# A change to a kernel

A Trainium2 kernel in raw Bass. Each change is traced through the code before it is run; then its result is given, and at the end why.

## The kernel

This version passes the check below. Parts that the changes do not touch are left out, as marked.

~~~python
import math
import concourse.bass as bass
from concourse import mybir
from contextlib import ExitStack
P = 128
BATCH, S, D = 8, 256, 128
NB = 2
TURNS = BATCH // NB
NT = NB * S // P
T = NT * P
H, DH = 16, 8
X_PARTS = (0, 0, 1, 1, 0, 2)
Y_PARTS = (0, 1, 0, 1, 2, 0)
NSEG = len(X_PARTS)
# ... lines 15 to 21 left out
E0, F0 = 8, 512
NC0 = F0 // P
N0 = NC0 * (E0 + 1)
RING = 3
# ... lines 26 to 29 left out
H3, E3, HD3, I3 = 8, 16, 16, 64
KS3 = NSEG * HD3
NEP = E3 * I3 // P
N3 = 2 * NEP
# ... lines 34 to 37 left out
NEG = -1.0e30
# ... lines 39 to 42 left out
    order = []
# ... lines 44 to 54 left out
    while any(t is not None for t in due):
# ... lines 56 to 76 left out
class Chain:
    def __init__(self, eng, sem):
        self.eng, self.sem, self.n = eng, sem, 0
    def __call__(self, ins):
        self.n += 1
        ins.then_inc(self.sem, 1)
        self.eng.wait_ge(self.sem, self.n)
# ... lines 84 to 88 left out
def flamingo(nc, A, out, turns=TURNS):
    f32, bf16, i32, u32 = mybir.dt.float32, mybir.dt.bfloat16, mybir.dt.int32, mybir.dt.uint32
    ALU, ACT, AX = mybir.AluOpType, mybir.ActivationFunctionType, mybir.AxisListType
    order = steps(turns)
    ctx = ExitStack()
    with ctx:
        def sb(name, shape, dt=f32):
            return ctx.enter_context(nc.sbuf_tensor(name, shape, dt))
        W = {}
# ... lines 98 to 100 left out
        ring = sb("l0_ring", [P, RING, 2, F0])
# ... lines 102 to 106 left out
        l0_exp_bo = sb("l0_exp_bo", [E0, P])
# ... lines 108 to 120 left out
        xT = [sb(f"xT{s}", [P, T]) for s in range(2)]
        cT = [sb(f"cT{s}", [P, T]) for s in range(2)]
# ... lines 123 to 127 left out
        m1 = sb("m1", [P, NT, S], i32)
        bfull = sb("bfull", [P, NT, S])
        b1q = sb("b1q", [P, 2, NT, S], bf16)
        qS = sb("qS", [P, NK, T], bf16)
        kS = sb("kS", [P, NK, T], bf16)
        kf = sb("kf", [P, T])
        qp = sb("qp", [P, 3, T], bf16)
        kp = sb("kp", [P, 3, T], bf16)
# ... lines 136 to 138 left out
        nmT = sb("nmT", [P, T], bf16)
        rc = sb("rc", [P, NT, H])
        att = sb("att", [P, NT, D])
        attT = sb("attT", [P, T])
        qf = attT
        pT = sb("pT", [P, NPB, 2 * T])
        oT = sb("oT", [P, 4, T])
# ... lines 146 to 153 left out
        hT = sb("hT", [P, 2, NC0, T])
        hid3 = hT[:].rearrange("p a c k -> p (a c) k")
        ex = sb("ex", [P, 4, T])
        rl = sb("rl", [P, 4, T])
# ... lines 158 to 172 left out
        qhT = kb[:, NT * F0:].rearrange("p (t c k) -> p t c k", t=NT, c=NC0)
        gates = sb("gates", [P, 32, E3])
        gb = gates[:].rearrange("p r e -> p (r e)").bitcast(bf16)
        qx = gb[:, 0:T].rearrange("p (t d) -> p t d", t=NT)
        qxT = gb[:, T:2 * T]
# ... lines 178 to 180 left out
        GT = rl[:, 3, :]
        part3 = rl[:, 0:2, :]
        sums3 = rl[:, 2:4, :]
        gate3 = sb("gate3", [P, 4, T])
        qp3 = gate3[:].rearrange("p n k -> p (n k)").bitcast(bf16)[:, 0:3 * T].rearrange("p (n k) -> p n k", n=3)
        qh3 = acc[:].rearrange("p t d -> p (t d)")
        rest3 = lg
        st3 = ex[:].rearrange("p j k -> p (j k)").bitcast(bf16).rearrange("p (h k) -> p h k", h=H3)
        gate_rows = nc.dram_tensor("f3_gate_rows", [P, T], f32).ap()
        homes = {"hT": hT[:].rearrange("p a c k -> p (a c k)"), "qP": qS[:].rearrange("p j k -> p (j k)").bitcast(f32),
                 "kP": kS[:].rearrange("p j k -> p (j k)").bitcast(f32), "rl": rl[:].rearrange("p a k -> p (a k)"),
                 "m1": m1[:].rearrange("p t k -> p (t k)").bitcast(f32), "ex": ex[:].rearrange("p a k -> p (a k)"),
                 "y": lg, "vfree": bfull[:].rearrange("p t k -> p (t k)"), "pT": pT[:].rearrange("p n k -> p (n k)"),
# ... lines 194 to 200 left out
        wo_sum = homes["oT"][:, F0:F0 + (E0 + 1) * P].rearrange("p (e d) -> p e d", d=P)
# ... lines 202 to 205 left out
        def sem(name):
            if name not in sems:
                sems[name] = ctx.enter_context(nc.semaphore(name))
            return sems[name]
# ... lines 210 to 222 left out
        def before(job, kind):
            jobs = [pair[kind] for pair in order if pair[kind] is not None]
            n = jobs.index(job)
            return jobs[n - 1] if n else None
        def attention_over(eng, job):
            last = before(job, 0)
            if last is not None:
                eng.wait_ge(*of("x_done", last[0], 8, 2 * last[1] + 1))
        def experts_over(eng, job):
# ... lines 232 to 237 stand in the diff
            eng.wait_ge(set_up, 5)
        block = ctx.enter_context(nc.Block())
        @block.gpsimd
        def _(pool):
            step = Chain(pool, sem("pool_step"))
            step(pool.memset(mhalf[:], -0.5))
            for row in (32, 96):
                step(pool.memset(kS[row:row + 32, :, :], 1.0))
            step(pool.memset(vA[:], 0.0))
            step(pool.memset(vA[:, :, :, DH:DH + 1], 1.0))
            pool.wait_ge(sem("setup_loaded"), 16 * len(SETUP_WEIGHTS))
            wo = [W["l0_wo"][:, e, :] for e in range(E0)] + [W["l0_wo8"]]
            for e in range(E0 + 1):
                part = [wo[e][:, fc * P:(fc + 1) * P] for fc in range(NC0)]
                step(pool.tensor_tensor(wo_sum[:, e, :], part[0], part[1], ALU.add))
                for fc in range(2, NC0):
                    step(pool.tensor_tensor(wo_sum[:, e, :], wo_sum[:, e, :], part[fc], ALU.add))
            pool.engine_nop().then_inc(sem("wo_sum"), 1)
            for dst, src in ((l2_bias_q, W["mask0_q"]), (l2_bias_k, W["mask0_k"])):
                step(pool.tensor_scalar(dst[:], src, 0.0, NEG, ALU.is_equal, ALU.mult))
            end_setup(pool)
            roots = [0, 0]
            def root(i):
                s = i % 2
# ... lines 262 to 282 stand in the diff
                step(pool.tensor_tensor(kf[:], kf[:], kp[:, 0, :], ALU.subtract))
                step(pool.tensor_copy(kp[:, 1, :], kf[:]))
                pool.tensor_tensor(kp[:, 2, :], kf[:], kp[:, 1, :], ALU.subtract).then_inc(sem("kp"), 1)
            def attention(i, a):
                yield 1.0
                if a == 3:
                    root(i)
                else:
                    attention_over(pool, (i, a))
# ... lines 292 to 300 stand in the diff
                yield 0.0
                if n == 1:
                    root(i)
                    yield 16.0
                    root(i)
                if n == 3:
                    done = 0
                    for k in range(N3):
                        a, ep = divmod(k, NEP)
                        if ep:
                            yield 31.0 + 3.0 * k
                            pool.wait_ge(sem("f3_prod"), N3 * i + k + 1)
                            if done:
                                pool.wait_ge(sem("f3_acc"), (N3 - 2) * i + done)
                            pool.tensor_tensor(sums3[:, a, :], sums3[:, a, :], part3[:, done % 2, :], ALU.add)\
                                .then_inc(sem("f3_acc"), 1)
                            done += 1
            for at, ff in order:
                play(attention(*at) if at else None, experts(*ff) if ff else None)
        @block.tensor
        def _(pe):
            pe.wait_ge(sem("setup_loaded"), 16 * len(SETUP_WEIGHTS))
            for m, (a, b) in enumerate((("l2_a1", "l2_b1"), ("l2_a3", "l2_b3"))):
# ... lines 324 to 338 left out
            for e in range(E0):
                last = pe.matmul(ps[0:E0, 5, 0:P], W["pick"][:, e, :], wo_sum[:, e + 1, :],
                                 start=e == 0, stop=e == E0 - 1)
# ... lines 342 to 350 left out
            def start_attention(i, a):
                attention_over(pe, (i, a))
# ... lines 353 to 361 left out
            def attention(i, a):
# ... lines 363 to 375 left out
                def scores_for_max(sl, n):
                    b, j = divmod(n, NK)
                    bias = {0: [], 1: [b1q[:, 0, 2 * b:2 * b + 2, :], b1q[:, 1, 2 * b:2 * b + 2, :]],
                            2: [l2_bias_q[:]]}[a]
                    for g in range(HP):
                        for k, part in enumerate(bias):
                            pe.matmul(bank(sl + g), ident_b[:], part.rearrange("p t k -> p (t k)"), start=k == 0,
                                      stop=False, skip_group_check=True)
                    for qt in range(2):
                        for g in range(HP):
                            row, at = 64 * g, b * S + qt * P
                            last = pe.matmul(bank(sl + g)[:, qt * S:(qt + 1) * S],
                                             qS[row:row + KS, j, at:at + P],
                                             kS[row:row + KS, j, b * S:(b + 1) * S],
                                             start=not bias, stop=True, skip_group_check=bool(bias))
# ... lines 391 to 397 left out
                def scores_for_exp(sl, v):
                    b, j = divmod(v, NK)
                    if j == 0:
                        pe.wait_ge(sem(f"shift_{b}"), 16 * HP * (m + 1))
                    bias = [l2_bias_k[:]] if a == 2 else []
                    for g in range(HP):
                        for part in bias:
                            pe.matmul(bank(sl + g), ident_b[:], part.rearrange("p t k -> p (t k)"), start=True,
                                      stop=False, skip_group_check=True)
                    for kt in range(2):
                        for g in range(HP):
                            row, at = 64 * g, b * S + kt * P
                            last = pe.matmul(bank(sl + g)[:, kt * S:(kt + 1) * S],
                                             kS[row:row + KX, j, at:at + P],
                                             qS[row:row + KX, j, b * S:(b + 1) * S],
                                             start=not bias, stop=True, skip_group_check=bool(bias))
                    last.then_inc(sem("s2"), 1)
                def values(w):
                    b, jj = divmod(w, NK // 2)
# ... lines 417 to 440 left out
                for name in ("k_stack", "q_stack"):
                    pe.wait_ge(sem(name), 16 * HP * NSEG * (m + 1))
                pe.wait_ge(*upto("vf", m, 1))
                if a == 1:
                    pe.wait_ge(sem("b1q_ready"), i + 1)
# ... lines 446 to 462 left out
                if a:
                    yield END + 3.0
                    pe.wait_ge(*upto("att_part", m, NB))
# ... lines 466 to 523 left out
            def selu_experts(i):
                s, g = i % 2, N0 * i
                def quarter(q):
                    e, t = divmod(q, NT)
                    if t == 0:
                        pe.wait_ge(sem("f0_h"), g + NC0 * (e + 1))
# ... lines 530 to 535 left out
                    last.then_inc(sem("f0_out"), 1)
# ... lines 537 to 539 left out
                for n in range(N0 + 5):
                    yield SLOT_0 * n
                    if n < N0:
                        e, fc = divmod(n, NC0)
                        k = (E0 + 1) * i + e
                        if fc == 0:
                            pe.wait_ge(sem(f"l0_in_{k % RING}"), 16 * (k // RING + 1))
# ... lines 547 to 550 left out
                    if n >= 6:
                        e, part = divmod(n - 6, NC0)
# ... lines 553 to 557 left out
                pe.wait_ge(sem("f0_act"), g + N0)
# ... lines 559 to 649 left out
            def head_experts(i):
# ... lines 651 to 661 left out
                def first(n):
                    k, h = divmod(n, 4)
                    a, ep = divmod(k, NEP)
                    if n == 0:
                        pe.wait_ge(sem("f3_stack"), 16 * NSEG * (i + 1))
                    if n >= 2:
                        pe.wait_ge(sem("f3_mid"), g + n - 1)
                    pe.matmul(bank(5 + n % 2), w1s[:, ep * P:(ep + 1) * P], st3[0:KS3, 4 * a + h, :],
                              start=True, stop=True).then_inc(sem("f3_in"), 1)
                def second(k):
                    pe.wait_ge(sem("f3_mid"), g + 4 * k + 4)
                    if k:
                        pe.wait_ge(sem("f3_prod"), N3 * i + k)
                    else:
                        pe.wait_ge(sem("f3_gT"), i + 1)
# ... lines 677 to 688 left out
                for k in range(N3):
                    yield 30.0 + 3.0 * k
                    second(k)
                    for n in range(4 * (k + 2), min(4 * (k + 3), 4 * N3)):
                        yield 30.5 + 3.0 * k + 0.6 * (n % 4)
                        first(n)
                yield 33.0 + 3.0 * N3
                pe.wait_ge(sem("f3_acc"), (N3 - 2) * (i + 1))
# ... lines 697 to 706 left out
        def _(act):
# ... lines 708 to 717 left out
            def attention(i, a):
# ... lines 719 to 724 left out
                if a == 1:
                    ins = act.activation(kf[:], bank(0), ACT.Identity, bias=W["l1_bk"][:])
# ... lines 727 to 738 left out
                if a == 1:
                    ins = act.activation(qf[:], bank(3), ACT.Identity, bias=q_bias[:], scale=SC)
# ... lines 741 to 748 left out
                for k, (kind, v) in enumerate(slots):
# ... lines 750 to 774 left out
            def class_attention(i):
# ... lines 776 to 783 left out
                yield 17.0
                act.wait_ge(sem("l3_max"), i + 1)
                for t in range(NT):
                    act.activation(ex3[:, t, :], bank(t // 2)[:, (t % 2) * S:(t % 2 + 1) * S], ACT.Exp,
                                   bias=colsa[:, 0, t:t + 1], accum_out=colsa[:, 1, t:t + 1])\
                       .then_inc(sem("l3_exp"), 1)
                yield 26.0
                act.wait_ge(sem("l3_pT_ps"), 2 * i + 1)
                act.activation(pT[:, 1, 0:T], bank(2), ACT.Copy).then_inc(sem("l3_pT_act"), 1)
                yield END + 14.0
# ... lines 794 to 807 stand in the diff
            def bit_layer(i):
                yield 7.0
                act.wait_ge(sem("f1_qxT_ps"), i + 1)
                act.activation(qxT, bank(7).bitcast(bf16)[:, 0:T], ACT.Copy).then_inc(sem("f1_qxT"), 1)
                yield 12.0
                for t in range(NT):
                    act.wait_ge(sem("f1_y"), NT * i + t + 1)
                    act.activation(hh[:, t, :], hT[:, 0, t, :], ACT.Gelu).then_inc(sem("f1_gelu"), 1)
                    act.wait_ge(sem("f1_gelu"), NT * i + t + 1)
                    act.activation(hT[:, 1, t, :], hh[:, t, :], ACT.Square, accum_out=cols[:, 0, t:t + 1])\
# ... lines 818 to 823 left out
            def silu_experts(i):
# ... lines 825 to 828 left out
                for n in range(N2):
# ... lines 830 to 833 left out
                    act.activation(ex[:, n % 2, :], bank(5), ACT.Silu,
                                   bias=W["l2_bias1"][:, n:n + 1]).then_inc(sem("f2_silu"), 1)
# ... lines 836 to 838 left out
            def head_experts(i):
                g = 4 * N3 * i
                yield 1.0
                act.wait_ge(sem("f3_h_ps"), i + 1)
                act.activation(qh3, bank(5), ACT.Identity, bias=W["l3_bm"][:]).then_inc(sem("f3_h"), 1)
# ... lines 844 to 846 left out
                for n in range(4 * N3):
                    yield (15.4 + 0.8 * n) if n < 8 else 31.0 + 3.0 * (n // 4 - 2) + 0.6 * (n % 4)
                    act.wait_ge(sem("f3_in"), g + n + 1)
                    if n >= 8:
                        act.wait_ge(sem("f3_out"), N3 * i + n // 4 - 1)
                    ep = (n // 4) % NEP
                    act.activation(hid3[:, n % 8, :], bank(5 + n % 2), ACT.Gelu, bias=W["l3_b1"][:, ep:ep + 1])\
# ... lines 854 to 859 left out
        def _(dve):
            step = Chain(dve, sem("dve_step"))
            dve.wait_ge(sem("setup_loaded"), 16 * len(SETUP_WEIGHTS))
            for n, name in enumerate(("l1_w1", "l1_w2")):
                step(dve.tensor_reduce(wsum[:, n:n + 1], W[name], AX.X, ALU.add, apply_absolute_value=True))
            dve.engine_nop().then_inc(sem("wsum_ready"), 1)
            dve.tensor_scalar(l0_exp_bias[:], W["l0_bi"][:], math.log(ALPHA), None, ALU.add)
            dve.tensor_scalar(q_bias[:], W["l1_bq"][:], SC, None, ALU.mult)
            w = W["l3_w1"]
            step(dve.tensor_copy(w1s[:], w))
            step(dve.scalar_tensor_tensor(w, w1s[:], W["less"][0:KS3, 0:1], w, ALU.mult, ALU.add))
            step(dve.tensor_copy(w1s[:], w))
            step(dve.scalar_tensor_tensor(w, w1s[:], W["less"][0:KS3, 1:2], w, ALU.mult, ALU.add))
            dve.tensor_copy(w1s[:], w)
            dve.tensor_reduce(wo3[:], W["l3_wo"].rearrange("p n d -> p d n"), AX.X, ALU.add)
            for m, name in enumerate(("l2_w1", "l2_w3")):
                dve.wait_ge(sem("lora"), m + 1)
                w = W[name][:].rearrange("p e h -> p (e h)")
                dve.tensor_tensor(w, w, ps[:, 4 * m:4 * m + 4, :].rearrange("p n k -> p (n k)"), ALU.add)\
# ... lines 879 to 881 left out
            dve.tensor_tensor(w, w, ps[:, 0:4, :].rearrange("p n k -> p (n k)"), ALU.add)
            dve.wait_ge(sem("colsum"), 1)
            dve.scalar_tensor_tensor(l0_gate_bo[:], bank(4, P), -LAMBDA * ALPHA, W["l0_gbo"], ALU.mult, ALU.add)
            dve.scalar_tensor_tensor(l0_exp_bo[:], ps[0:E0, 5, 0:P], -LAMBDA * ALPHA, W["l0_ebo"],
                                     ALU.mult, ALU.add)
            dve.wait_ge(sem("wabs"), 1)
            step(dve.tensor_scalar(wmean[:], bank(6, 2), 1.0 / (D * F0), 1e-5, ALU.mult, ALU.max))
            step(dve.reciprocal(wscale[:], wmean[:]))
            for n, (name, dst) in enumerate((("l1_w1", w1q), ("l1_w2", w2q))):
                step(dve.tensor_scalar(W[name], W[name], wscale[:, n:n + 1], -1.0, ALU.mult, ALU.max))
                step(dve.tensor_scalar(W[name], W[name], 1.0, MAGIC, ALU.min, ALU.add))
                step(dve.tensor_scalar(dst[:], W[name], -MAGIC, None, ALU.add))
            dve.wait_ge(sem("tg_ready"), 1)
            dve.tensor_scalar(tgl[:], tg[:, 4:5], LAMBDA, None, ALU.mult)
# ... lines 896 to 901 left out
            def statistics(i, src):
# ... lines 903 to 909 left out
                dve.tensor_scalar(vare[s][:], mv[s][:, :, 1], EPS, None, ALU.add).then_inc(sem(f"var_ready_{s}"), 1)
            def normal(i, src):
                s = i % 2
                root(i)
                for t in range(NT):
                    ins = dve.tensor_scalar(xn[s][:, t, :], src[:, t, :], mv[s][:, t, 0:1], rstd[s][:, t:t + 1],
                                            ALU.subtract, ALU.mult)
                ins.then_inc(sem(f"xn_ready_{s}"), 1)
            def add_to_x(i, n, src, gate):
                s = i % 2
                dve.scalar_tensor_tensor(x[s][:], src, gate, x[s][:], ALU.mult, ALU.add)\
                   .then_inc(sem(f"x_done_{s}"), 1)
                dve.wait_ge(*of("x_done", i, 8, n))
            def add_projected(i, n, banks_, bias, gate, to):
                to = to.rearrange("p (t d) -> p t d", t=NT)
                step(dve.tensor_tensor(to, banks_.rearrange("p (t d) -> p t d", t=NT),
                                       bias[:].unsqueeze(1).to_broadcast([P, NT, D]), ALU.add))
                add_to_x(i, n, to, tg[:, gate:gate + 1])
            def attention(i, a):
# ... lines 929 to 955 left out
                dve.tensor_tensor(qp[:, 2, :], rest_a, qp[:, 1, :], ALU.subtract).then_inc(sem("qp"), 1)
                def maxima(sl, n):
# ... lines 958 to 962 left out
                    if j == NK - 1:
# ... lines 964 to 966 left out
                        dve.scalar_tensor_tensor(parts[:, :, :, 1, :], row, CAP, parts[:, :, :, 0, :], ALU.min,
                                                 ALU.subtract).then_inc(sem("max_parts"), 1)
                def add_bias(sl, v):
# ... lines 970 to 973 left out
                    dve.tensor_tensor(both, both, full, ALU.add).then_inc(sem("biased"), 1)
# ... lines 975 to 988 left out
                for k, (kind, n) in enumerate(slots):
# ... lines 990 to 993 left out
                    if kind == "exp":
                        if a == 1:
                            if n == 0:
                                dve.wait_ge(sem("bfull_ready"), i + 1)
# ... lines 998 to 1005 left out
                if a == 0:
                    dve.wait_ge(*upto("att_part", m, NB))
# ... lines 1008 to 1016 left out
            def class_attention(i):
# ... lines 1018 to 1040 left out
                dve.tensor_copy(pT[:, 1, T:2 * T], bank(3)).then_inc(sem("l3_pT_dve"), 1)
# ... lines 1042 to 1066 left out
            def expert_weights(done, i):
# ... lines 1068 to 1071 left out
                dve.tensor_tensor(gw[:], oh[:, 0], oh[:, 1], ALU.add).then_inc(sem(done), 1)
# ... lines 1073 to 1098 left out
            def selu_experts(i):
                s, g = i % 2, N0 * i
                lgv = lg.rearrange("p (t d) -> p t d", t=NT)
                def gate():
                    dve.wait_ge(sem("f0_out"), g + NT)
                    dve.scalar_tensor_tensor(lgv, bank(7).rearrange("p (t d) -> p t d", t=NT), LAMBDA,
                                             l0_gate_bo[:].unsqueeze(1).to_broadcast([P, NT, D]),
                                             ALU.mult, ALU.add).then_inc(sem("f0_out_read"), NT)
# ... lines 1107 to 1115 left out
                for n in range(N0 + 6):
                    yield SLOT_0 * n + 1.6
                    e, part = divmod(n - 9, NC0)
                    if part == 0 and e == 0:
                        gate()
                    if part == 0 and e >= 1:
                        dve.wait_ge(sem("f0_out"), g + NT * (e + 1))
# ... lines 1123 to 1126 left out
                    if n < N0:
                        e, fc = divmod(n, NC0)
                        dve.wait_ge(sem("f0_act"), g + n + 1)
                        if fc == 0 and e >= 2:
                            dve.wait_ge(sem("f0_out"), g + NT * (e - 1))
                        dve.scalar_tensor_tensor(hT[:, e % 2, fc, :], ex[:, n % 4, :], ALPHA, rl[:, n % 4, :],
                                                 ALU.min, ALU.add).then_inc(sem("f0_h"), 1)
                yield SLOT_0 * (N0 + 8)
                dve.wait_ge(sem("f0_out_read"), g + N0)
# ... lines 1136 to 1138 left out
            def bit_layer(i):
# ... lines 1140 to 1146 left out
                for t in range(NT):
                    yield 10.0 + t
                    dve.wait_ge(sem("f1_h_ps"), NT * i + t + 1)
                    dve.scalar_tensor_tensor(hT[:, 0, t, :], bank(5 + t % 2), cols[:, 6, t:t + 1], W["l1_b1"][:],
                                             ALU.mult, ALU.add).then_inc(sem("f1_y"), 1)
# ... lines 1152 to 1158 left out
                for t in range(NT):
                    ins = dve.scalar_tensor_tensor(y[:, t, :], bank(7)[:, t * P:(t + 1) * P], cols[:, 6, t:t + 1],
                                                   W["l1_b2"][:], ALU.mult, ALU.add)
                step(ins)
                add_to_x(i, 4, y[:], tg[:, 5:6])
            def silu_experts(i):
# ... lines 1165 to 1171 left out
                dve.tensor_tensor(tws[:], mx8[:, 0:NT, 1], mx8[:, 0:NT, 0], ALU.subtract)\
# ... lines 1173 to 1175 left out
                step(dve.tensor_scalar(tws[:], tw[:, :, 1], 1.0, None, ALU.add))
                step(dve.reciprocal(tw[:, :, 0], tws[:]))
                step(dve.tensor_tensor(tw[:, :, 1], tw[:, :, 1], tw[:, :, 0], ALU.mult))
                chosen()
                expert_weights("f2_gate", i)
                for n in range(N2 + 3):
                    yield SLOT_2 * n + 2.0
                    if n < N2:
                        e, hc = divmod(n, NH2)
# ... lines 1185 to 1188 left out
                        dve.scalar_tensor_tensor(hT[:, e % 2, hc, :], bank(6), W["l2_bias3"][:, n:n + 1],
                                                 ex[:, n % 2, :], ALU.add, ALU.mult).then_inc(sem("f2_g"), 1)
# ... lines 1191 to 1200 left out
                step(dve.scalar_tensor_tensor(x[s][:], acc[:], tg[:, 6:7], x[s][:], ALU.mult, ALU.add))
# ... lines 1202 to 1204 left out
            def head_experts(i):
                yield 2.0
                dve.wait_ge(sem("f3_h"), i + 1)
                step(dve.tensor_copy(qp3[:, 0, :], qh3))
                step(dve.tensor_tensor(rest3, qh3, qp3[:, 0, :], ALU.subtract))
                step(dve.tensor_copy(qp3[:, 1, :], rest3))
                step(dve.tensor_tensor(qp3[:, 2, :], rest3, qp3[:, 1, :], ALU.subtract))
                dve.engine_nop().then_inc(sem("f3_parts"), 1)
# ... lines 1213 to 1219 left out
                dve.tensor_tensor(rl[:, 0, :].rearrange("p (r e) -> p r e", e=E3), lgv,
                                  mx8[:, :, 0:1].to_broadcast([P, 32, E3]), ALU.subtract)\
# ... lines 1222 to 1228 left out
                for k in range(2):
                    ins = dve.tensor_tensor(oh16[:, k], W["iota"][:].unsqueeze(1).to_broadcast([P, 32, E3]),
                                            ixf[:, :, k:k + 1].to_broadcast([P, 32, E3]), ALU.is_equal)
                step(ins)
                step(dve.tensor_tensor(oh16[:, 0], oh16[:, 0], oh16[:, 1], ALU.add))
                dve.wait_ge(sem("f3_exp"), i + 1)
                step(dve.tensor_reduce(gsum[:], gates[:], AX.X, ALU.add))
                step(dve.reciprocal(gsum[:], gsum[:]))
                step(dve.tensor_tensor(gates[:], gates[:], oh16[:, 0], ALU.mult))
                raw = gates[:].rearrange("p (n g) (q e) -> p n g q e", g=4, e=2)
                scale = gsum[:].rearrange("p (n g) -> p n g", g=4).unsqueeze(3).to_broadcast([P, 8, 4, NEP])
                for e in range(2):
                    dve.tensor_tensor(gates3[:, :, :, :, e], raw[:, :, :, :, e], scale, ALU.mult)\
# ... lines 1242 to 1244 left out
                dve.tensor_copy(GT, bank(7)).then_inc(sem("f3_gT"), 1)
                done = 0
                for k in range(N3):
                    yield 30.8 + 3.0 * k
                    a, ep = divmod(k, NEP)
                    n = N3 * i + k
                    dve.wait_ge(sem("f3_out"), n + 1)
                    dve.wait_ge(sem(f"f3_gate_in_{k % 4}"), 16 * (n // 4 + 1))
                    if ep and done >= 2:
                        dve.wait_ge(sem("f3_acc"), (N3 - 2) * i + done - 1)
                    to = part3[:, done % 2, :] if ep else sums3[:, a, :]
                    dve.scalar_tensor_tensor(to, bank(7), W["l3_b2"][:, ep:ep + 1], gate3[:, k % 4, :],
                                             ALU.add, ALU.mult).then_inc(sem("f3_prod"), 1)
                    done += ep > 0
                yield 35.0 + 3.0 * N3
                dve.wait_ge(sem("f3_o_ps"), i + 1)
                add_projected(i, 8, bank(5), W["l3_fbo"], 7, lg)
            layers = (selu_experts, bit_layer, silu_experts, head_experts)
            for at, ff in order:
                play((attention(*at) if at[1] < 3 else class_attention(at[0])) if at else None,
                     layers[ff[1]](ff[0]) if ff else None)
        @block.sync
        def _(sp):
            for name in SETUP_WEIGHTS:
                sp.dma_start(W[name] if name in SETUP_ONLY else W[name][:], A[name]).then_inc(sem("setup_loaded"), 16)
            rest = [name for name in WEIGHTS if name not in SETUP_WEIGHTS and name != "l0_wio"]
            for name in rest:
                source = A[name].bitcast(bf16) if WEIGHTS[name][1] == "b" else A[name]
                sp.dma_start(W[name][:], source).then_inc(sem("weights_loaded"), 16)
            spread_rows = gate_rows.rearrange("(k r) t -> k r t", r=8)
# ... lines 1275 to 1285 stand in the diff
                sp.dma_start(cr[:], cv[:, i * NT:(i + 1) * NT, :]).then_inc(sem("ctx_loaded"), 16)
            context_in(0)
# ... lines 1288 to 1294 stand in the diff
            sp.wait_ge(sem("weights_loaded"), 16 * len(rest))
            sp.sem_inc(set_up, 1)
            sp.wait_ge(set_up, 5)
# ... lines 1298 to 1306 stand in the diff
                    sp.wait_ge(*upto("s2", m - 1, 2 * NK))
                for n, part in enumerate(Y_PARTS):
                    for g in range(HP):
                        row = 64 * g + DH * n
                        sp.dma_start(kS[row:row + DH, :, :], kp[64 * g:64 * g + 64, part, :])\
                          .then_inc(sem("k_stack"), 16)
                yield 10.0
                sp.wait_ge(*upto("qp", m, 1))
                for n, part in enumerate(X_PARTS):
                    for g in range(HP):
# ... lines 1317 to 1327 stand in the diff
                        yield times[k] + 1.0
                        sp.wait_ge(*upto("nmT", m, b + 1))
                        for g in range(HP):
                            row = 64 * g + KS
                            sp.dma_start(qS[row:row + 2, :, b * S:(b + 1) * S],
                                         nmT[2 * NK * g:2 * NK * (g + 1), b * S:(b + 1) * S])\
                              .then_inc(sem(f"shift_{b}"), 16)
                if a == 0 and i + 1 < turns:
# ... lines 1336 to 1348 stand in the diff
                    for k, part in enumerate(X_PARTS):
                        sp.dma_start(st3[HD3 * k:HD3 * (k + 1), :, :], qp3[:, part, :]).then_inc(sem("f3_stack"), 16)
                    if i + 2 < turns:
                        x_in(i + 2)
                    yield 26.0
                    sp.wait_ge(sem("f3_stack"), 16 * NSEG * (i + 1))
                    sp.wait_ge(sem("f3_gT"), i + 1)
                    sp.dma_start(gate_rows, GT).then_inc(sem("f3_rows_out"), 16)
                    sp.wait_ge(sem("f3_rows_out"), 16 * (i + 1))
                    for k in range(N3):
                        yield 28.0 if k < 4 else 31.2 + 3.0 * (k - 4)
                        if k >= 4:
                            sp.wait_ge(sem("f3_prod"), N3 * i + k - 3)
                        sp.dma_start(gate3[:, k % 4, :], spread_rows[k].unsqueeze(1).to_broadcast([8, HD3, T]))\
                          .then_inc(sem(f"f3_gate_in_{k % 4}"), 16)
                    yield 36.0 + 3.0 * N3
                    sp.wait_ge(*of("x_done", i, 8, 8))
                    sp.dma_start(ov[:, i * NT:(i + 1) * NT, :], x[i % 2][:]).then_inc(sem(f"stored_{i % 2}"), 16)
                    sp.wait_ge(sem(f"stored_{i % 2}"), 16 * (i // 2 + 1))
                    sp.sem_inc(sem(f"x_free_{i % 2}"), 1)
            for at, ff in order:
                play(attention(*at) if at and at[1] < 3 else None, experts(*ff) if ff else None)
SLOT_0, SLOT_2 = 2.2, 4.2
WEIGHTS = {
    "ident": ([P, P], "f"), "ones": ([P, P], "f"), "pick": ([P, E0, E0], "f"), "iota": ([P, E3], "f"),
    "g": ([P, 8], "f"),
    "l0_wq": ([P, P], "f"), "l0_wk": ([P, P], "f"), "l0_wv": ([P, P], "f"),
# ... lines 1376 to 1379 left out
    "adj_q": ([P, 2, S], "f"), "adj_k": ([P, 2, S], "f"), "mask0_q": ([P, 2, S], "i"), "mask0_k": ([P, 2, S], "i"),
    "l0_wio": ([E0 + 1, P, 2 * F0], "f"), "l0_bi": ([P, (E0 + 1) * NC0], "f"),
    "l0_wo": ([P, E0, F0], "f"), "l0_wo8": ([P, F0], "f"),
    "l0_gbo": ([P, P], "f"), "l0_ebo": ([E0, P], "f"),
# ... lines 1384 to 1395 left out
SETUP_ONLY = {
    "l1_w1": ("m1", 0), "l1_w2": ("m1", F0), "l2_a1": ("hT", 0), "l2_b1": ("hT", E2 * P),
# ... lines 1398 to 1404 left out
def layout(I):
# ... lines 1406 to 1411 left out
    o = {"ident": np.eye(P, dtype=f), "ones": np.ones((P, P), f),
         "pick": np.repeat(np.eye(E0, dtype=f)[None], P, 0), "iota": rows(np.arange(E3, dtype=f))}
# ... lines 1414 to 1416 left out
    for a, (q, k, v) in enumerate((("Wq", "Wk", "Wv"), ("Wq", "Wk", "Wv"), ("wq", "wk", "wv"))):
        for name, w in (("q", q), ("k", k), ("v", v)):
            o[f"l{a}_w{name}"] = I[f"L{a}_xattn_{w}"].T if name == "v" else by_row(I[f"L{a}_xattn_{w}"]).T
    o["l1_wo"], o["l2_wo"] = I["L1_xattn_Wo"].T, I["L2_xattn_wo"].T
    o["l1_bq"], o["l1_bk"] = by_row(I["L1_xattn_bq"]), by_row(I["L1_xattn_bk"])
    o["l1_bv"], o["l1_bo"], o["l2_bo"] = rows(I["L1_xattn_bv"]), rows(I["L1_xattn_bo"]), rows(I["L2_xattn_bo"])
    o["adj_q"], o["adj_k"] = tiles(I["L1_xattn_adj"]), tiles(I["L1_xattn_adj"].T)
    m0 = I["mask_1x1xSxS2_ik0"][0, 0]
    o["mask0_q"], o["mask0_k"] = tiles(m0), tiles(m0.T)
    m1 = I["mask_Bx1xSxS2_ik1"][:, 0]
    o["mask1_q"] = m1.reshape(BATCH * S, S)
    o["mask1_k"] = m1.transpose(0, 2, 1).reshape(BATCH * S, S)
# ... lines 1429 to 1431 left out
    o["l0_bi"] = bi.reshape(-1, P).T
    by_part = wo.reshape(E0 + 1, NC0, P, P).transpose(0, 2, 1, 3).reshape(E0 + 1, P, F0)
    o["l0_wio"] = np.concatenate([wi, by_part], 2)
    o["l0_wo"], o["l0_wo8"] = by_part[0:E0].transpose(1, 0, 2), by_part[E0]
    o["l0_gbo"], o["l0_ebo"] = rows(I["L0_ffn_gate_bo"]), I["L0_ffn_exp_bo"]
    o["l1_w1"], o["l1_b1"] = I["L1_ffn_w1"].T, rows(I["L1_ffn_b1"])
    o["l1_w2"] = I["L1_ffn_w2"].T.reshape(NC0, P, P).transpose(1, 0, 2).reshape(P, F0)
    o["l1_b2"] = rows(I["L1_ffn_b2"])
    o["l2_wg"] = I["L2_ffn_Wg"].T
    for n in "13":
# ... lines 1442 to 1444 left out
        o[f"l2_bias{n}"] = I["L2_ffn_b" + n].reshape(-1, P).T
# ... lines 1446 to 1452 left out
    o["l3_wm"] = I["L3_ffn_Wm"].reshape(P, H3, HD3).transpose(0, 2, 1).reshape(P, P)
    o["l3_bm"] = I["L3_ffn_bm"].reshape(H3, HD3).T.reshape(P, 1)
    emb = np.zeros((HD3, H3, H3, E3), f)
# ... lines 1456 to 1458 left out
    o["l3_w1"] = np.tile(I["L3_ffn_W1"].transpose(1, 0, 2).reshape(HD3, E3 * I3), (NSEG, 1))
    less = np.zeros((P, 2), f)
    for n, part in enumerate(Y_PARTS):
        less[HD3 * n:HD3 * (n + 1), 0:part] = -1.0
    o["less"] = less
    o["l3_b1"] = I["L3_ffn_b1"].reshape(NEP, P).T
    w2 = np.zeros((2, I3, NEP, 2, HD3), f)
# ... lines 1466 to 1468 left out
    b2 = np.broadcast_to(I["L3_ffn_b2"].reshape(NEP, 2, HD3)[None], (4, NEP, 2, HD3))
    o["l3_b2"] = b2.transpose(0, 2, 3, 1).reshape(P, NEP)
    fo = np.broadcast_to(I["L3_ffn_Wo"].reshape(2, 4, 1, HD3, P), (2, 4, 2, HD3, P))
# ... lines 1472 to 1474 left out
def kernel(**inputs):
# ... lines 1476 to 1480 left out
    A = {k: nc.dram_tensor("in_" + k, v.shape, mybir.dt.from_np(v.dtype), kind="ExternalInput").ap()
         for k, v in arrays.items()}
    out = nc.dram_tensor("out_x", (BATCH * S, D), mybir.dt.float32, kind="ExternalOutput").ap()
    flamingo(nc, A, out)
    r = run(nc, [{"in_" + k: v for k, v in arrays.items()}], core_ids=[0])
    return r.results[0]["out_x"].reshape(BATCH, S, D)
~~~

## The check

Each version is built for the chip and then run in the instruction-level simulator with its race detector on. The run must end, and the outputs must be finite and agree with the reference within bounds. A version can fail by a data race, a semaphore race, a deadlock, NaN or inf, wrong values, a read of memory that it has not written, or a refusal by the build. The simulator fills memory that was never written with NaN and refuses most reads of bytes that still belong to an earlier tile. The race detector takes semaphore waits and drains, with what follows from them, as order. Queue order serves between TensorE's matmuls and transposes, except in the row-tile case below; on another engine it does not order a compute instruction's write after an earlier compute instruction's read, whatever the distance. It also counts as data races, when nothing orders them, two engines on one PSUM bank and 32-partition quadrant, reads included; two matmuls from different row tiles of one tiling mode into one bank and quadrant; and two Pool instructions in which different Q7 cores both read or both write the same 16 partitions, the cores being counted from each operand's start partition. A wait on an engine's compute instruction covers its earlier compute instructions. Most reads of SBUF or PSUM bytes last written under another tensor's name are refused, padding included.

## Change 1, to the kernel above

~~~diff
--- before.py
+++ after.py
@@ -232,6 +232,9 @@
             last = before(job, 1)
             if last is not None:
                 eng.wait_ge(*of("x_done", last[0], 8, 2 * last[1] + 2))
+        def expert_in(eng, k):
+            eng.dma_start(ring[:, k % RING], A["l0_wio"][k % (E0 + 1)].rearrange("p (a b) -> p a b", a=2))\
+               .then_inc(sem(f"l0_in_{k % RING}"), 16)
         set_up = sem("set_up")
         def end_setup(eng):
             eng.drain().then_inc(set_up, 1)
@@ -262,21 +265,23 @@
                 roots[s] += 1
                 pool.wait_ge(sem(f"var_ready_{s}"), roots[s])
                 pool.tensor_tensor(rstd[s][:], vare[s][:], mhalf[:], ALU.pow).then_inc(sem(f"rstd_ready_{s}"), 1)
-            def biases(i):
-                for side, adj in ((0, W["adj_q"]), (1, W["adj_k"])):
-                    pool.wait_ge(sem("masks_loaded"), 16 * (2 * i + side + 1))
-                    pool.tensor_scalar(bfull[:], m1[:], 0.0, NEG, ALU.is_equal, ALU.mult)\
-                        .then_inc(sem("mask_read"), 1)
-                    pool.wait_ge(sem("mask_read"), 2 * i + side + 1)
-                    for b in range(NB):
-                        step(pool.tensor_tensor(bfull[:, 2 * b:2 * b + 2, :], bfull[:, 2 * b:2 * b + 2, :],
-                                                adj[:], ALU.add))
-                    if side == 0:
-                        step(pool.tensor_copy(b1q[:, 0], bfull[:]))
-                        step(pool.tensor_tensor(bfull[:], bfull[:], b1q[:, 0], ALU.subtract))
-                        step(pool.tensor_copy(b1q[:, 1], bfull[:]))
-                        pool.engine_nop().then_inc(sem("b1q_ready"), 1)
-                pool.engine_nop().then_inc(sem("bfull_ready"), 1)
+            mq = A["mask1_q"].rearrange("(n p) k -> p n k", p=P)
+            mk = A["mask1_k"].rearrange("(n p) k -> p n k", p=P)
+            def mask_in(i, side):
+                pool.dma_start(m1[:], (mq, mk)[side][:, i * NT:(i + 1) * NT, :]).then_inc(sem("masks_loaded"), 16)
+            def bias(i, side):
+                pool.wait_ge(sem("masks_loaded"), 16 * (2 * i + side + 1))
+                step(pool.tensor_scalar(bfull[:], m1[:], 0.0, NEG, ALU.is_equal, ALU.mult))
+                for b in range(NB):
+                    step(pool.tensor_tensor(bfull[:, 2 * b:2 * b + 2, :], bfull[:, 2 * b:2 * b + 2, :],
+                                            (W["adj_q"], W["adj_k"])[side][:], ALU.add))
+                if side:
+                    pool.engine_nop().then_inc(sem("bfull_ready"), 1)
+            def query_bias(i):
+                step(pool.tensor_copy(b1q[:, 0], bfull[:]))
+                step(pool.tensor_tensor(bfull[:], bfull[:], b1q[:, 0], ALU.subtract))
+                step(pool.tensor_copy(b1q[:, 1], bfull[:]))
+                pool.engine_nop().then_inc(sem("b1q_ready"), 1)
             def keys(m):
                 pool.wait_ge(*upto("kf", m, 1))
                 step(pool.tensor_copy(kp[:, 0, :], kf[:]))
@@ -292,9 +297,27 @@
                     root(i)
                     yield 3.0
                     keys(place(i, a))
-                    if a == 1:
-                        yield 6.0
-                        biases(i)
+                    if i % 2 and a == 0:
+                        yield 10.0
+                        mask_in(i - 1, 0)
+                        yield 14.0
+                        bias(i - 1, 0)
+                        mask_in(i - 1, 1)
+                        yield 24.0
+                        query_bias(i - 1)
+                        yield 32.0
+                        bias(i - 1, 1)
+                    if a == 1 and i % 2 == 0:
+                        yield 10.0
+                        mask_in(i + 1, 0)
+                    if a == 1 and i % 2:
+                        yield 5.0
+                        bias(i, 0)
+                        mask_in(i, 1)
+                        yield 12.0
+                        query_bias(i)
+                        yield 22.0
+                        bias(i, 1)
                 yield END + 8.0
                 root(i)
             def experts(i, n):
@@ -794,14 +817,26 @@
                 norm_T(i, LN_OF_FFN[3])
             def selu_experts(i):
                 g = N0 * i
-                for n in range(N0):
+                for n in range(N0 + 4):
                     yield SLOT_0 * n + 1.0
+                    e, part = divmod(n - 9, NC0)
+                    k = (E0 + 1) * i + e + RING
+                    if part == 0 and e >= 0 and k < (E0 + 1) * turns:
+                        act.wait_ge(sem("f0_out"), g + NT * (e + 1))
+                        expert_in(act, k)
+                    if n >= N0:
+                        continue
                     act.wait_ge(sem("f0_in"), g + n + 1)
                     if n >= 4:
                         act.wait_ge(sem("f0_h"), g + n - 3)
                     act.activation(ex[:, n % 4, :], bank(5 + n % 2), ACT.Exp, bias=l0_exp_bias[:, n:n + 1])
                     act.activation(rl[:, n % 4, :], bank(5 + n % 2), ACT.Relu, bias=W["l0_bi"][:, n:n + 1])\
                        .then_inc(sem("f0_act"), 1)
+                yield SLOT_0 * (N0 + 6) + 0.5
+                for k in ((E0 + 1) * i + E0 - 1 + RING, (E0 + 1) * i + E0 + RING):
+                    if k < (E0 + 1) * turns:
+                        act.wait_ge(sem("f0_out"), g + NT * (k - RING - (E0 + 1) * i + 1))
+                        expert_in(act, k)
                 yield SLOT_0 * (N0 + 6) + 1.0
                 act.wait_ge(sem("f0_gT_ps"), i + 1)
                 act.activation(gT, ps[0:8, 6, :], ACT.Copy).then_inc(sem("f0_gT"), 1)
@@ -1275,11 +1310,6 @@
             xv = A["x"].rearrange("(n p) d -> p n d", p=P)
             cv = A["ctx"].rearrange("(n p) d -> p n d", p=P)
             ov = out.rearrange("(n p) d -> p n d", p=P)
-            mq = A["mask1_q"].rearrange("(n p) k -> p n k", p=P)
-            mk = A["mask1_k"].rearrange("(n p) k -> p n k", p=P)
-            def expert_in(k):
-                sp.dma_start(ring[:, k % RING], A["l0_wio"][k % (E0 + 1)].rearrange("p (a b) -> p a b", a=2))\
-                  .then_inc(sem(f"l0_in_{k % RING}"), 16)
             def x_in(i):
                 sp.dma_start(xn[i % 2][:], xv[:, i * NT:(i + 1) * NT, :]).then_inc(sem(f"x_loaded_{i % 2}"), 16)
             def context_in(i):
@@ -1288,7 +1318,7 @@
             x_in(0)
             x_in(1)
             for k in range(RING):
-                expert_in(k)
+                expert_in(sp, k)
             for s in range(2):
                 sp.sem_inc(sem(f"x_free_{s}"), 1)
             sp.wait_ge(sem("setup_loaded"), 16 * len(SETUP_WEIGHTS))
@@ -1298,9 +1328,6 @@
             def attention(i, a):
                 m = place(i, a)
                 yield 0.0
-                if a == 1:
-                    attention_over(sp, (i, a))
-                    sp.dma_start(m1[:], mq[:, i * NT:(i + 1) * NT, :]).then_inc(sem("masks_loaded"), 16)
                 yield 4.0
                 sp.wait_ge(*upto("kp", m, 1))
                 if m:
@@ -1317,11 +1344,6 @@
                         row = 64 * g + DH * n
                         sp.dma_start(qS[row:row + DH, :, :], qp[64 * g:64 * g + 64, part, :])\
                           .then_inc(sem("q_stack"), 16)
-                if a == 1:
-                    yield 12.0
-                    sp.wait_ge(sem("mask_read"), 2 * i + 1)
-                    sp.wait_ge(sem("masks_loaded"), 16 * (2 * i + 1))
-                    sp.dma_start(m1[:], mk[:, i * NT:(i + 1) * NT, :]).then_inc(sem("masks_loaded"), 16)
                 slots, times = slots_of(grouped(i, a))
                 for k, (kind, b) in enumerate(slots):
                     if kind == "shift":
@@ -1336,13 +1358,6 @@
                     sp.wait_ge(sem("cT_ps"), i + 1)
                     context_in(i + 1)
             def experts(i, n):
-                if n == 0:
-                    for e in range(E0 + 1):
-                        yield SLOT_0 * (NC0 * e + 11)
-                        k = (E0 + 1) * i + e + RING
-                        if k < (E0 + 1) * turns:
-                            sp.wait_ge(sem("f0_out"), N0 * i + NT * (e + 1))
-                            expert_in(k)
                 if n == 3:
                     yield 5.0
                     sp.wait_ge(sem("f3_parts"), i + 1)
~~~

### Trace

1. The hunks in order.
 - `expert_in(eng, k)` becomes shared: a DMA into `ring[:, k % 3]`, `l0_in_{k%3}` += 16.
 - Pool's `biases` splits into `mask_in`, `bias` and `query_bias` on `m1`, `bfull`, `b1q`; `mask_read` goes, and `masks_loaded` is now raised by Pool DMAs.
 - Pool attention places those pieces at new times, turn i-1's bias going into job (i odd, 0).
 - ScalarE `selu_experts` runs to N0 + 4, with ring loads inside and two more after the loop.
 - SP loses its definitions of mask and ring loads, the mask DMAs with `attention_over`, and the loop of expert loads; its three initial ring loads stay.

2. Pool masks, buffer `m1`. The DMAs are issued as (0,0), (0,1), (1,0), (1,1), (2,0) and so on. The first is in job (1,0), the second after `bias(0, 0)`, the third in job (0,1), the fourth after `bias(1, 0)`. `bias(i, side)` waits for `16 * (2 * i + side + 1)`: 16, 32, 48, 64. Each DMA is waited for before the next is issued, so one only is in flight on that semaphore. Could a DMA overwrite `m1` while it is read? The only printed reader is `step(pool.tensor_scalar(bfull[:], m1[:], ...))`, and `Chain` waits for its completion. The setup contents of `m1` (`l1_w1` and `l1_w2`) are behind `eng.wait_ge(set_up, 5)`. The DMA copies int32 to int32 as SP did, with the same slices; a plain DMA from GpSimd is legal.

3. Pool biases, buffers `bfull` and `b1q`. In job (1,1), `bias(1, 0)` overwrites `bfull` that DVE read in job (0,1). `attention_over(pool, (i, a))` stands before it, and its `x_done` comes from DVE after those reads. The same wait covers PE's reads of `b1q`, through the results DVE used. For (3,0) the wait names a later DVE instruction than (1,1), provided the jobs alternate as the code suggests; `steps` is left out. Inside one turn each Pool write is a `step`, so subtract, copy and the second mask's write follow in order. `b1q_ready` and `bfull_ready` rise once per turn, matching `i + 1`.

4. Pool could now stall: in job (1,1) the second bias is at 22, after the bit layer's `root(i)` at 16. Would DVE reach its `bfull_ready` wait before issuing the statistics that this root needs? The slot times and the statistics position are left out. Eight maxima per batch must precede the exponentials after the query stack at 10, which makes a cycle unlikely, but the printed lines do not settle it.

5. SP's removed waits. `attention_over(sp, ...)` stood only in a == 1; the stack DMAs wait on `kp`, `s2` and `qp` themselves, and they run with a = 0 and 2 without the removed wait. The two removed waits on `mask_read` and `masks_loaded` guarded only the second mask DMA, whose replacement was closed in step 2.

6. ScalarE ring loads. Constants: E0 = 8, NC0 = 4, N0 = 36, RING = 3. The old SP loop issued e = 0 to 8 once each, `k = 9 * i + e + 3`. The new loop has `for n in range(N0 + 4)`, n = 0 to 39, with `divmod(n - 9, NC0)`.
 - n = 1 and 5: part 0, e = -2 and -1, excluded by `e >= 0`.
 - n = 9: e = 0, k = 3 for i = 0, waits `f0_out` >= 4, ring slot 0.
 - n = 13: e = 1, k = 4, waits 8. n = 21: e = 3, k = 6, waits 16.
 - n = 33: e = 6, k = 9, waits 28.
 - n = 37: n - 9 = 28, e = 7, part 0, k = 10, waits 32. The load stands above `if n >= N0: continue`, so it is issued.
 - n = 41 would be e = 8, beyond the range.
So the loop issues e = 0 to 7.

7. The tail: `for k in ((E0 + 1) * i + E0 - 1 + RING, (E0 + 1) * i + E0 + RING)`. For i = 0 these are 10 and 11, that is, e = 7 and e = 8. Is k = 10 really issued twice? Its guard is `k < (E0 + 1) * turns` = 36, which holds; its wait is `g + NT * (10 - 3 - 0 + 1)` = 32, already met at n = 37. Nothing skips it. Chunk 10 is therefore loaded twice, both into `ring[:, 1]`, both adding 16 to `l0_in_1`. The same happens for i = 1 (k = 19) and i = 2 (k = 28); i = 3 gives 37 and is skipped.

8. What orders the two loads? No ScalarE line between them waits on `l0_in_1`. The next reader of that semaphore is PE in the expert job of i = 1, e = 1, later in `order`; ScalarE's second issue does not depend on it. The Trainium skill's DMA page says that two DMAs through the same engine and queue are not ordered in their writes, and that the completion semaphore is what orders them. Two writes of the same bytes of `ring` are thus unordered. That they carry the same data does not make them ordered.

9. The reader. Slot 1 receives k = 1, 4, 7, 10, so PE's wait for k = 10 is `16 * (10 // 3 + 1)` = 64. Initial count before is 48; the two copies take it to 80. At 64 the second copy need not have landed, so PE's read of `ring[:, 1]` is unordered with its write, even if the copies finished in issue order. The DMA page also warns that two DMAs in flight sharing one semaphore can fill each other's count: a wait of 64 may be met by a mixture. For k = 13 PE needs 80, already reached by the extra load before chunk 13 arrives. So stale weights may follow later, and the count stays off from there.

10. Other ring facts. The waits themselves are right: `f0_out` >= g + 4(e + 1) means PE has finished with chunk e in that slot. ScalarE at n = 37 has already issued all 36 activation pairs, so waiting for `f0_out` 32 does not hold back what PE and DVE need. `SLOT_0 * (N0 + 6) + 0.5` falls before the gate copy at + 1.0, and the later `f0_out` 36 is likewise reachable.

11. Weighing. The duplicate load of e = 7 happens with certainty in the first turn. Its first consequence is a write onto `ring[:, 1]` while the earlier write of the same bytes is unordered, followed by PE's read under a count that does not cover it. A semaphore race at `l0_in_1` and wrong weights at k = 13 are consequences met later; a deadlock at step 4 is only conceivable. The forecast is a data race on `ring`, with a report of the semaphore as the nearest alternative.

Verdict before the run: it fails with a data race (chance of passing: 4 in 100).

### Result

The version failed with a data race.

~~~text
RaceCondition: Single-core race (core 0)
WRITE(l0_ring) without proper synchronization with prior op WRITE(l0_ring) that updates l0_in_1 to 64, but this WRITE only waited on l0_in_1 >= 48. Both are SDMA packets (numbered per (queue, engine) ring, over the whole run, in the order their producers registered them): prior is packets on HWDGE queue of Activation (qActDynamicHW) engines 0,1,2,3,4,5,6,7,8,9,10,11,12,13,14,15 (#7 on engine 0); current is packets on HWDGE queue of Activation (qActDynamicHW) engines 0,1,2,3,4,5,6,7,8,9,10,11,12,13,14,15 (#8 on engine 0): same ring (engine 0), but no packet from #7 up to (not including) #8 carr [cut]
Prior Instruction I-7925 : ACT DMACopy wait:S[f0_out]>=32 out=[dt.float32@l0_ring_set+1024:[[3072, 128], [1, 1024]]] in=[dt.float32@in_l0_wio_set+131072:[[1024, 128], [1, 1024]]] queue=qActDynamicHW mode=Copy oob_is_err=True cce_op=AluOpType.bypass single_packet=False ant_dge_precooked=True  update:S[l0_in_1]+=16
Current Instruction I-7929 : ACT DMACopy wait:S[f0_out]>=32 out=[dt.float32@l0_ring_set+1024:[[3072, 128], [1, 1024]]] in=[dt.float32@in_l0_wio_set+131072:[[1024, 128], [1, 1024]]] queue=qActDynamicHW mode=Copy oob_is_err=True cce_op=AluOpType.bypass single_packet=False ant_dge_precooked=True  update:S[l0_in_1]+=16
~~~

## Trying a fix

Step 7 found this: I-7925 and I-7929 are its two copies of chunk 10. The prior raises l0_in_1 to 64, the current is covered only to 48. The cut message adds nothing needed. A repair drops e = 7 from the tail and keeps the loop's earlier load.

~~~diff
--- before.py
+++ after.py
@@ -834,5 +834,5 @@
                        .then_inc(sem("f0_act"), 1)
                 yield SLOT_0 * (N0 + 6) + 0.5
-                for k in ((E0 + 1) * i + E0 - 1 + RING, (E0 + 1) * i + E0 + RING):
+                for k in ((E0 + 1) * i + E0 + RING,):
                     if k < (E0 + 1) * turns:
                         act.wait_ge(sem("f0_out"), g + NT * (k - RING - (E0 + 1) * i + 1))
~~~

The loop issues e = 0 to 7 and the tail only e = 8, so each chunk is loaded once and every l0_in count matches PE's wait again. The tail still waits for f0_out of 36 in the first turn. What remains open is whatever the early stop hid: the Pool bias placement of step 4, and buffers behind left-out lines. The printed waits make a second fault unlikely. Chance of passing: 84 in 100.

The patched version passed the check.

The run confirms the repair in the simulator (it was not run on a chip): with the tail's surplus e = 7 load gone, the check finds no race, stall or wrong value. The patch cures the fault, adds no wait and keeps the whole move to ScalarE and Pool, with every load that PE needs. The Pool hunks were in the run but were not tested alone.

## Why change 1 failed

The rule that decides: within one ring a later DMA's write is not ordered after an earlier DMA's write, and only the full completion count shows that the data landed. It stands in the Trainium skill's DMA page. Before the change SP issued each chunk once. After the first three, each load stood behind the `f0_out` of the slot's previous chunk, and PE had already awaited that previous chunk's load.

A chip could be harmed (not run). The copies carry equal data, but the extra 16 puts `l0_in_1` at 80, the count PE awaits for k = 13, so PE may read slot 1 before chunk 13 lands.

The trace in hindsight. The forecast of the trace was right. Steps 7 and 8 decided it, and they hold: the loop and the tail share an index, and no wait on the load's semaphore stands between the two issues. The repeats at k = 19 and 28 and the skipped 37 are right as well.

Steps 3 and 4 rested on `steps` and slot times that are left out, and "Eight maxima per batch" on an unprinted value. The patched version changes one ScalarE line and keeps the Pool hunks as they were. Its pass therefore shows that the check finds neither the stall of step 4 nor a race on `m1`, `bfull` or `b1q` once the duplicate is gone. The surplus count of steps 9 and 11 came from the duplicate load and goes with it.

To carry over. When a loop of DMA loads is split into an interleaved loop and a tail, list every index each part issues and check that each is loaded exactly once; a duplicate issued with no wait for the first load's completion leaves two unordered writes, and any duplicate puts its semaphore ahead of the count that the later waits on it assume.
